# A change to a kernel

A Trainium2 kernel in raw Bass. Each change is traced through the code before it is run; then its result is given, and at the end why.

## The inputs

From the reference program:

~~~python
kernel_name = 'mk_flamingo_gated_d1_seqx_r8_b4b61e'
~~~

The reference program's inputs, by name, type and shape:

~~~text
x: float32 [16, 128, 128]
ctx_2048: float32 [16, 128, 256]
mask_BxS2_fk1: float32 [16, 128]
g_xattn: float32 [1]
g_ffn: float32 [1]
L0_xattn_W_src: float32 [256, 256]
L0_xattn_b_src: float32 [256]
L0_xattn_W_tgt: float32 [128, 128]
L0_xattn_b_tgt: float32 [128]
L0_xattn_W_out: float32 [128, 256]
L0_xattn_b_out: float32 [128]
L0_ffn_w1: float32 [8, 352, 128]
L0_ffn_w2: float32 [8, 128, 352]
L0_ffn_w3: float32 [8, 352, 128]
L0_ffn_new_w1: float32 [1, 352, 128]
L0_ffn_new_w2: float32 [1, 128, 352]
L0_ffn_new_w3: float32 [1, 352, 128]
L0_ffn_gate_weight: float32 [8, 128]
L0_ffn_new_gate_weight: float32 [1, 128]
L0_ffn_gate_bias: float32 [1]
~~~

## The kernel

This version passes the check below. Parts that the changes do not touch are left out, as marked.

~~~python
from contextlib import ExitStack
import concourse.bass as bass
from concourse import mybir
ALU = mybir.AluOpType
ACT = mybir.ActivationFunctionType
AX = mybir.AxisListType
F32 = mybir.dt.float32
BF16 = mybir.dt.bfloat16
I32 = mybir.dt.int32
P = 128
NB = 16
D = 128
FC = 2
H, HD = 8, 16
HP = 32
UN = 4
NG = NB // UN
GT = UN * P
NE, HID = 9, 352
CH = [(0, 128), (128, 128), (256, 96)]
NC = len(CH)
KH_POOL, KH_DVE = 2, 5
NT = 2 * NB + NE - 1
# ... lines 24 to 29 stand in the diff
LN_EPS = 1e-5
TOP_EPS = 1e-20
KNEE = 8.0
# ... lines 33 to 39 stand in the diff
    with ExitStack() as ctx:
        def sb(name, shape, dt=F32):
            return ctx.enter_context(nc.sbuf_tensor(name, shape, dt))
        def ps(name, shape):
            return ctx.enter_context(nc.psum_tensor(name, shape, F32))
        def sem(name):
            return ctx.enter_context(nc.semaphore(name))
        cst = sb("cst", [P, NCONST])
        at, part = 0, {}
# ... lines 49 to 51 left out
        ident, head_rows, low_first = part["ident"], part["head_rows"], part["low_first"]
        gates, tgates = sb("gates", [P, 2]), sb("tgates", [P, 2])
        w_src = sb("w_src", [P, FC, 2 * D])
        w_tgt = sb("w_tgt", [P, D])
        w_out, w_outg = sb("w_out", [P, 2, D]), sb("w_outg", [P, 2, D])
        b_key, b_qry = sb("b_key", [P, 1]), sb("b_qry", [P, 1])
# ... lines 58 to 66 stand in the diff
        xs = sb("xs", [P, NB, D])
# ... lines 68 to 74 stand in the diff
        vals = sb("vals", [P, NB, D])
        q_cur = sb("q_cur", [P, UN, P])
        v_cur = sb("v_cur", [P, UN, H, HP])
        mx = sb("mx", [P, 2, H])
        shifted, probs = sb("shifted", [P, 2, H, P]), sb("probs", [P, 2, H, P])
        probsT = sb("probsT", [P, 2, H, P])
# ... lines 81 to 103 stand in the diff
        yt = flat[1][:, 2 * NC * P:2 * NC * P + TR * D].rearrange("p (r d) -> p r d", r=TR)
        n13, n2 = NE * 2 * HID, NE * NC * D
# ... lines 106 to 110 left out
        ps_a, ps_b = ps("ps_a", [P, GT]), ps("ps_b", [P, GT])
        bank = [score_ps[:, i // 2, UN * (i % 2):UN * (i % 2) + UN, :] for i in range(4)]
        bank += [pt_ps[:, 0, :, :], pt_ps[:, 1, :, :]]
        bank = [b.rearrange("p a t -> p (a t)") for b in bank] + [ps_a[:, :], ps_b[:, :]]
# ... lines 115 to 121 stand in the diff
        st_out = sem("st_out")
        dve_chain, act_chain, pool_set = sem("dve_chain"), sem("act_chain"), sem("pool_set")
        scaled_w = sem("scaled_w")
        stats1, var1, rstd1, ln1 = sem("stats1"), sem("var1"), sem("rstd1"), sem("ln1")
        xn1_turned, xn1_copied = sem("xn1_turned"), sem("xn1_copied")
        v_mm, k_mm, q_mm, r_mm = sem("v_mm"), sem("k_mm"), sem("q_mm"), sem("r_mm")
        v_done, k_done, q_done, r_done = sem("v_done"), sem("k_done"), sem("q_done"), sem("r_done")
        kh_pool, kh_dve, kh_act, res_done, bias_set = sem("kh_pool"), sem("kh_dve"), sem("kh_act"), sem("res_done"), sem("bias_set")
        cur_set, scores, maxed, shift, prob = sem("cur_set"), sem("scores"), sem("maxed"), sem("shift"), sem("prob")
        pt_a, pt_b, pt_copied, pv, o_copied = sem("pt_a"), sem("pt_b"), sem("pt_copied"), sem("pv"), sem("o_copied")
# ... lines 132 to 155 stand in the diff
            return not isinstance(b, int) or b >= n
        def tile_turns(eng, step):
            for k in range(TR):
# ... lines 159 to 167 left out
        def _(sp):
            sp.dma_start(xs[:, 0:UN, :], x[0:UN].rearrange("b t d -> t b d")).then_inc(ld_x[0], 16)
            sp.dma_start(cst[:], consts).then_inc(ld_first, 16)
            sp.dma_start(w_src[:], w_srcT).then_inc(ld_first, 16)
            sp.dma_start(w_tgt[:], w_tgtT).then_inc(ld_first, 16)
            with sp.Fori(0, NG // 2) as i:
# ... lines 174 to 191 stand in the diff
            for g in range(NG):
                for c in range(2):
                    sp.dma_start(ys[:, c, g * UN:(g + 1) * UN, :], y_tok[:, c, g * UN:(g + 1) * UN, :]).then_inc(ld_y[g], 16)
# ... lines 195 to 199 left out
        def _(act):
# ... lines 201 to 218 left out
            with act.Fori(0, NG // 2) as i:
                for r in range(2):
# ... lines 221 to 223 left out
                    nc.scalar.copy(xn1T[:, r, :], ps_a[:, :]).then_inc(xn1_copied, 1)
                    act.wait_ge(k_done, j + 2)
                    for h in range(KH_DVE, H):
# ... lines 227 to 233 stand in the diff
                        act.wait_ge(pv, b - 1)
                    act.wait_ge(pt_a, b + 1)
                    nc.scalar.copy(probsT[:, q, 0:UN, :], pt_ps[:, 0, :, :]).then_inc(pt_copied, 1)
                    act.wait_ge(pt_b, b + 1)
                    nc.scalar.copy(probsT[:, q, UN:H, :], pt_ps[:, 1, :, :]).then_inc(pt_copied, 1)
# ... lines 239 to 245 stand in the diff
                    if after(b, 2):
                        act.wait_ge(o_mm, b - 1)
                    nc.scalar.copy(updT[:, r % 2, :], ps_b[:, 0:P]).then_inc(u_copied, 1)
                if on(k, 1):
                    b = k - 1
                    act.wait_ge(pv, b + 1)
                    if after(b, 2):
                        act.wait_ge(o_turned, b - 1)
                    nc.scalar.copy(oT[:, (r - 1) % 2, :, :], ps_a[:, 0:2 * P].rearrange("p (a t) -> p a t", a=2)).then_inc(o_copied, 1)
                if on(k, 0):
                    act.wait_ge(shift, k + 1)
# ... lines 257 to 274 stand in the diff
                if has(k, 1):
# ... lines 276 to 286 left out
                if has(k, 0):
# ... lines 288 to 290 left out
                    nc.scalar.copy(xgT[:, r % 2, :], bank[6][:, 0:P]).then_inc(x_copied, 1)
            tile_turns(act, tile)
        @block.gpsimd
# ... lines 294 to 308 stand in the diff
                nc.gpsimd.tensor_tensor(rs1[:, here], ve1[:, here], minus_half[:], ALU.pow).then_inc(rstd1, 1)
            with pool.Fori(0, NG // 2) as i:
                for r in range(2):
                    j = i * 2 + r
                    pool.wait_ge(k_done, j + 2)
                    for h in range(KH_POOL):
                        last = nc.gpsimd.tensor_tensor(kheads[:, h, bass.ds(j * GT, GT)], kT[:, r, :],
                                                       head_rows[:, h:h + 1].to_broadcast([P, GT]), ALU.mult)
                    last.then_inc(kh_pool, 1)
# ... lines 318 to 324 stand in the diff
                    nc.gpsimd.tensor_copy(q_cur[:, r, :], qT[:, bass.ds(k * P, P)])
# ... lines 326 to 355 stand in the diff
                        pool.wait_ge(ids_copied, NT)
                    pool.indirect_dma_start(y_rows[:, :], bass.IndirectOffsetOnAxis(ap=ids[:, place:place + 1], axis=0), yt[:, place, :], None,
                                            bounds_check=last_row, oob_is_err=False).then_inc(st_y[place], 16)
            tile_turns(pool, tile)
        @block.vector
        def _(dve):
            links = [0]
            def link(ins):
                links[0] += 1
# ... lines 365 to 373 stand in the diff
                    nc.vector.bn_stats(st1[:, b, :], xs[:, b, :]).then_inc(stats1, 1)
                dve.wait_ge(stats1, (j + 1) * UN)
                for b in range(j * UN, (j + 1) * UN):
                    last = nc.vector.bn_aggr(mv1[:, b, :], st1[:, b, :])
# ... lines 378 to 380 left out
            with dve.Fori(0, NG // 2) as i:
                for r in range(2):
# ... lines 383 to 401 left out
                    for h in range(KH_POOL, KH_DVE):
                        last = nc.vector.tensor_scalar(kheads[:, h, bass.ds(j * GT, GT)], kT[:, r, :], head_rows[:, h:h + 1], None, ALU.mult)
                    last.then_inc(kh_dve, 1)
                    dve.wait_ge(q_mm, j + 1)
                    nc.vector.scalar_tensor_tensor(qT[:, cols], bank[2], b_qry[:, 0:1], mask_b[:, cols], ALU.add, ALU.mult).then_inc(q_done, 1)
                    dve.wait_ge(r_mm, j + 3)
# ... lines 408 to 415 stand in the diff
                    turned = ps_b[:, 0:2 * P].rearrange("p (h c) -> p h c", h=H)
                    nc.vector.reciprocal(rden[:, q, :], turned[:, :, HD]).then_inc(rdened, 1)
                    dve.wait_ge(rdened, b + 1)
                    if after(b, 2):
                        dve.wait_ge(u_turned, b - 1)
                    nc.vector.tensor_tensor(upd[:, q, :].rearrange("p (h d) -> p h d", h=H), turned[:, :, 0:HD],
                                            rden[:, q, :].unsqueeze(2).to_broadcast([P, H, HD]), ALU.mult).then_inc(normed, 1)
# ... lines 423 to 431 stand in the diff
                    dve.wait_ge(scores, k + 1)
                    nc.vector.tensor_reduce(mx[:, q, :], score_ps[:, q, :, :], AX.X, ALU.max).then_inc(maxed, 1)
                    dve.wait_ge(maxed, k + 1)
                    if after(k, 2):
# ... lines 436 to 441 stand in the diff
                    dve.wait_ge(o_mm, b + 1)
                    if after(b, 2):
                        dve.wait_ge(ln2, b - 1)
                    nc.vector.tensor_tensor(x2[:, q, :], ps_b[:, 2 * P:3 * P], here, ALU.add).then_inc(x2_done, 1)
                    dve.wait_ge(x2_done, b * 3 + 1)
                    nc.vector.bn_stats(st2[:, q, :], x2[:, q, :]).then_inc(x2_done, 1)
                    dve.wait_ge(x2_done, b * 3 + 2)
                    nc.vector.tensor_scalar(here, x2[:, q, :], 1.0, None, ALU.mult).then_inc(x2_kept, 1)
# ... lines 450 to 512 stand in the diff
                if has(k, 2):
# ... lines 514 to 526 left out
                if has(k, 2):
                    t, place = k - 2, (r - 2) % TR
                    turn = i if r >= 2 else i - 1
# ... lines 530 to 535 stand in the diff
                here = slice(g * UN, (g + 1) * UN)
# ... lines 537 to 541 left out
        def _(pe):
            pe.wait_ge(ld_first, 3 * 16)
            pe.wait_ge(scaled_w, 1)
            with pe.Fori(0, NG // 2) as i:
                for r in range(2):
# ... lines 547 to 560 left out
                    for b in range(UN):
                        last = nc.tensor.transpose(ps_a[:, b * P:(b + 1) * P], xn1[:, r, b, :], ident)
# ... lines 563 to 565 left out
                    nc.tensor.matmul(bank[2], w_tgt[:], xn1T[:, r, :], start=True, stop=True).then_inc(q_mm, 1)
                    pe.wait_ge(r_done, j + 1)
# ... lines 568 to 574 stand in the diff
                    if after(k, 2):
                        pe.wait_ge(shift, k - 1)
                    for half in range(2):
                        dst = score_ps[:, q, half * UN:(half + 1) * UN, :]
                        nc.tensor.matmul(dst, q_cur[:, r, :], kheads[:, half * UN:(half + 1) * UN, bass.ds(k * P, P)], start=True, stop=False)
                        last = nc.tensor.matmul(dst, share[:], bias_b[:, bass.ds(k * P, P)].unsqueeze(1).to_broadcast([P, UN, P]),
# ... lines 581 to 590 left out
                if on(k, 1):
                    b, q = k - 1, (r - 1) % 2
                    pe.wait_ge(prob, b + 1)
                    for half, done in enumerate((pt_a, pt_b)):
                        if after(b, 1):
                            pe.wait_ge(pt_copied, b * 2 - 1 + half)
                        for h in range(UN):
                            last = nc.tensor.transpose(pt_ps[:, half, h, :], probs[:, q, half * UN + h, :], ident)
                        last.then_inc(done, 1)
                if on(k, 3):
                    b, q = k - 3, (r - 3) % 2
                    pe.wait_ge(ln2, b + 1)
# ... lines 603 to 609 stand in the diff
                    nc.tensor.transpose(ps_b[:, 0:P], upd[:, q, :], ident).then_inc(u_turned, 1)
                if on(k, 1):
                    b, q, place = k - 1, (r - 1) % 2, (r - 1) % UN
                    if after(b, 2):
                        pe.wait_ge(l_copied, b - 1)
                    for h in range(H):
                        pe.wait_ge(pt_copied, b * 2 + 1 + h // UN) if h % UN == 0 else None
                        row = HP * (h % UN)
                        last = nc.tensor.matmul(ps_a[row:row + HP, (h // UN) * P:(h // UN + 1) * P], v_cur[:, place, h, :], probsT[:, q, h, :],
# ... lines 619 to 649 stand in the diff
            loaded, carried = {}, pe.alloc_register("carried")
            def expert(t, at):
                if at not in loaded:
# ... lines 653 to 700 left out
def kernel(x, ctx_2048, mask_BxS2_fk1, g_xattn, g_ffn, L0_xattn_W_src, L0_xattn_b_src, L0_xattn_W_tgt, L0_xattn_b_tgt,
# ... lines 702 to 713 left out
    parts = {
        "ident": np.eye(P),
        "head_rows": np.arange(P)[:, None] // HD == np.arange(H),
        "low_first": np.arange(NE, 0, -1),
# ... lines 718 to 723 stand in the diff
    arrays = {
        "x": x,
        "ctxT": split(np.asarray(ctx_2048).reshape(NB * P, FC * P).T),
# ... lines 727 to 739 left out
        "gate_b": np.concatenate([np.zeros(NE - 1, np.float32), L0_ffn_gate_bias]),
    }
    arrays = {"in_" + k: np.ascontiguousarray(v) for k, v in arrays.items()}
# ... lines 743 to 749 stand in the diff
    return r.results[0]["out_0"]
~~~

## The check

Each version is built for the chip and then run in the instruction-level simulator with its race detector on. The run must end, and the outputs must be finite and agree with the reference within bounds. A version can fail by a data race, a semaphore race, a deadlock, NaN or inf, wrong values, a read of memory that it has not written, or a refusal by the build. The simulator fills memory that was never written with NaN and refuses most reads of bytes that still belong to an earlier tile.

## Change 1, to the kernel above

~~~diff
--- before.py
+++ after.py
@@ -24,6 +24,7 @@
 TR = 8
 RW = D + 2
 C_ID, C_WEIGHT = D, D + 1
+CAP = NB * P + P
 NOWHERE = 1 << 20
 SCALE = HD ** -0.5
 MASKED = -1.0e30
@@ -33,7 +34,8 @@
 FLOOR = -88.72
 STRETCH = 1024.0
 TAKEN = -1.0e6
-CONSTS = {"ident": P, "head_rows": H, "low_first": NE, "tile_first": NB, "experts_below": NE * NE, "tiles": NT, "rows_below": P}
+CONSTS = {"ident": P, "head_rows": H, "low_first": NE, "tile_first": NB, "experts_below": NE * NE, "tiles": NT, "rows_below": P,
+          "first_rows": NE, "first_ids": 2 * UN, "nowhere": 1}
 NCONST = sum(CONSTS.values())
 def build(nc, x, ctxT, mask, maskT, g2, consts, w_srcT, b_src, w_tgtT, b_tgt, w_outT, b_out,
           w13T, w2T, gateT, gate_b, x_rows, y_rows, out):
@@ -58,9 +60,7 @@
         b_val = sb("b_val", [P, D])
         b_res, b_resg = sb("b_res", [P, D]), sb("b_resg", [P, D])
         mask_t, live_t = sb("mask_t", [P, NB]), sb("live_t", [P, NB])
-        stage = sb("stage", [P, 2, NB, RW])
-        room = stage[:].rearrange("p c b w -> p (c b w)")
-        mask_b = room[:, 0:NB * P]
+        mask_b = sb("mask_b", [P, NB * P])
         bias_b = sb("bias_b", [P, NB * P], BF16)
         share = sb("share", [P, P], BF16)
         minus_half = sb("minus_half", [P, UN])
@@ -68,7 +68,7 @@
         st1, mv1 = sb("st1", [P, NB, 6]), sb("mv1", [P, NB, 2])
         ve1, rs1 = sb("ve1", [P, NB]), sb("rs1", [P, NB])
         xn1, xn1T = sb("xn1", [P, 2, UN, D]), sb("xn1T", [P, 2, GT])
-        ctx_r = room[:, NB * P:NB * P + 2 * FC * GT].rearrange("p (r f t) -> p r f t", r=2, f=FC)
+        ctx_r = sb("ctx_r", [P, 2, FC, GT])
         kT = sb("kT", [P, 2, GT])
         qT = sb("qT", [P, NB * P])
         kheads = sb("kheads", [P, H, NB * P])
@@ -81,23 +81,30 @@
         oT = sb("oT", [P, 2, 2, P])
         rden, upd, updT = sb("rden", [P, 2, H]), sb("upd", [P, 2, D]), sb("updT", [P, 2, P])
         st2, mv2, ve2, rs2 = sb("st2", [P, 2, 6]), sb("mv2", [P, 2, 2]), sb("ve2", [P, 2]), sb("rs2", [P, 2])
-        x2, xn2 = sb("x2", [P, 2, D]), sb("xn2", [P, 2, D])
-        xn2T = sb("xn2T", [P, NB * P])
+        x2, xn2 = sb("x2", [P, 2, D]), sb("xn2", [P, UN, D])
+        xn2T = sb("xn2T", [P, 2, P])
         gate_w, gate_bb = sb("gate_w", [P, NE]), sb("gate_bb", [P, NE])
-        lgT = qT[0:NE, :]
-        z, sig, key, pick = (sb(n, [P, NB, NE]) for n in ("z", "sig", "key", "pick"))
-        one, two, cw = (sb(n, [P, NB, NE]) for n in ("one", "two", "cw"))
-        both = sb("both", [P, NB, NE], BF16)
-        high = sb("high", [P, NB * NE + 1])
-        best, first, total = (sb(n, [P, NB]) for n in ("best", "first", "total"))
+        GZ = UN * NE
+        logits, sigs = sb("logits", [P, 2 * GZ + 1]), sb("sigs", [P, 2 * GZ + 1])
+        key, pick = sb("key", [P, UN, NE]), sb("pick", [P, UN, NE])
+        choices, chosen_of = sb("choices", [P, 2, UN, NE]), sb("chosen_of", [P, 2, UN, NE])
+        both = sb("both", [P, UN, NE], BF16)
+        best, first, total, sel_sig = sb("best", [P, UN]), sb("first", [P, UN]), sb("total", [P, UN]), sb("sel_sig", [P, 2, UN])
+        ranks = sb("ranks", [P, GZ + NE])
         rows_below, ones = sb("rows_below", [P, P], BF16), sb("ones", [P, P], BF16)
-        filled, below = sb("filled", [P, NE, NB]), sb("below", [P, NE, NE])
-        tiles_of, start, end, first_row = (sb(n, [P, NE]) for n in ("tiles_of", "start", "end", "first_row"))
-        slot_f, slot = sb("slot_f", [P, 2, NB]), sb("slot", [P, 2, NB], I32)
+        next_row = sb("next_row", [P, NE])
+        label, slot_f, slot = sb("label", [P, 2, UN, 2]), sb("slot_f", [P, 2, UN]), sb("slot", [P, 2, UN], I32)
+        stage = sb("stage", [P, 2, UN, RW])
+        pad_at = sb("pad_at", [1, NE], I32)
+        count, filled, below = sb("count", [1, NE]), sb("filled", [1, NE, NB]), sb("below", [1, NE, NE])
+        tiles_of, start, end, skip = (sb(n, [1, NE]) for n in ("tiles_of", "start", "end", "skip"))
+        skipped, row_f, row_of = sb("skipped", [1, NT, NE]), sb("row_f", [1, NT]), sb("row_of", [1, NT], I32)
+        ranked_row = sb("ranked_row", [P, UN, NE])
         passed, expert_f = sb("passed", [1, NT, NE]), sb("expert_f", [1, NT])
         expert_of = sb("expert_of", [1, NT], I32)
         pad_row = sb("pad_row", [P, RW])
-        xg, xgT, ids, no_id = sb("xg", [P, TR, RW]), sb("xgT", [P, 2, P]), sb("ids", [P, TR], I32), sb("no_id", [P, 1], I32)
+        ids_in = sb("ids_in", [P, TR], I32)
+        xg, xgT, ids, zero = sb("xg", [P, TR, RW]), sb("xgT", [P, 2, P]), sb("ids", [P, TR], I32), sb("zero", [P, 1], I32)
         flat = [t[:].rearrange("p a h t -> p (a h t)") for t in (shifted, probs)] + [kheads[:].rearrange("p h t -> p (h t)")]
         gated, hid = (flat[0][:, i * 2 * HID:(i + 1) * 2 * HID].rearrange("p (r h) -> p r h", r=2) for i in range(2))
         hidT = flat[1][:, 0:2 * NC * P].rearrange("p (r c t) -> p r c t", r=2, c=NC)
@@ -115,7 +122,8 @@
         ld_first, ld_out, ld_mask, ld_gate = (sem(n) for n in ("ld_first", "ld_out", "ld_mask", "ld_gate"))
         ld_x = [sem(f"ld_x{n}") for n in range(NG)]
         ld_ctx = [sem(f"ld_ctx{n}") for n in range(2)]
-        ld_w13, ld_w2, st_pad, st_rows = sem("ld_w13"), sem("ld_w2"), sem("st_pad"), sem("st_rows")
+        ld_w13, ld_w2, st_pad = sem("ld_w13"), sem("ld_w2"), sem("st_pad")
+        st_rows = [sem(f"st_rows{n}") for n in range(UN)]
         ld_tile = [sem(f"ld_tile{n}") for n in range(TR)]
         st_y = [sem(f"st_y{n}") for n in range(TR)]
         ld_y = [sem(f"ld_y{n}") for n in range(NG)]
@@ -132,24 +140,27 @@
         o_turned, rdened, normed, u_turned, u_copied = (sem(n) for n in ("o_turned", "rdened", "normed", "u_turned", "u_copied"))
         o_mm, x2_done, x2_kept, var2, rstd2, ln2, l_turned, l_copied = (sem(n) for n in (
             "o_mm", "x2_done", "x2_kept", "var2", "rstd2", "ln2", "l_turned", "l_copied"))
-        lg_mm, lg_copied, lg_turned, lg_biased, sig_exp = (sem(n) for n in (
-            "lg_mm", "lg_copied", "lg_turned", "lg_biased", "sig_exp"))
+        lg_mm, lg_kept, lg_ready, sig_exp, route_chain = (sem(n) for n in (
+            "lg_mm", "lg_kept", "lg_ready", "sig_exp", "route_chain"))
         ids_copied = sem("ids_copied")
-        pad_set, staged, ids_set, chosen, ranked, slots_set, table_set = (sem(n) for n in (
-            "pad_set", "staged", "ids_set", "chosen", "ranked", "slots_set", "table_set"))
+        pad_set, staged, chosen, ranked, ranks_kept, label_set, pads_known, rows_known, table_set = (sem(n) for n in (
+            "pad_set", "staged", "chosen", "ranked", "ranks_kept", "label_set", "pads_known", "rows_known", "table_set"))
         x_turned, x_copied, h1_mm, h3_mm, silu_done, hid_done = (sem(n) for n in (
             "x_turned", "x_copied", "h1_mm", "h3_mm", "silu_done", "hid_done"))
         ha_turned, hb_turned, ha_copied, hb_copied, y_mm, y_done, y_added = (sem(n) for n in (
             "ha_turned", "hb_turned", "ha_copied", "hb_copied", "y_mm", "y_done", "y_added"))
         block = ctx.enter_context(nc.Block())
         def turns(eng, step):
-            for k in range(UN):
-                step(k, k)
-            with eng.Fori(1, NG) as g:
+            for k in range(2 * UN):
+                step(k, k % UN, k // UN)
+            with eng.Fori(2, NG) as i:
                 for r in range(UN):
-                    step(g * UN + r, r)
-            for k in range(NB, NB + 3):
-                step(k, k % UN)
+                    step(i * UN + r, r, i)
+            for k in range(NB, NB + 8):
+                step(k, k % UN, k // UN)
+        def routed(k, i, lag):
+            group = i - lag
+            return group if not isinstance(k, int) or 0 <= group < NG else None
         def on(k, lag):
             return not isinstance(k, int) or 0 <= k - lag < NB
         def after(b, n):
@@ -174,18 +185,25 @@
                 for r in range(2):
                     sp.wait_ge(r_mm, i * 2 + r + 1)
                     sp.dma_start(ctx_r[:, r, :, :], ctxT[:, :, bass.ds((i * 2 + r) * GT, GT)]).then_inc(ld_ctx[r], 16)
-            sp.wait_ge(pad_set, 2)
-            sp.dma_start(x_rows.rearrange("(n p) w -> p n w", p=P), pad_row[:].unsqueeze(1).to_broadcast([P, NT, RW])).then_inc(st_pad, 16)
             sp.wait_ge(scores, NB)
             sp.dma_start(w13, w13T.rearrange("e p a b -> p e a b")).then_inc(ld_w13, 16)
             sp.dma_start(w2, w2T.rearrange("e p a b -> p e a b")).then_inc(ld_w2, 16)
-            sp.wait_ge(st_rows, 2 * NB * 16)
+            sp.wait_ge(pads_known, 1)
+            for e in range(NE):
+                at = sp.value_load(pad_at[0:1, e:e + 1], min_val=e * CAP, max_val=e * CAP + NB * P)
+                sp.dma_start(x_rows[bass.ds(at, P), :], pad_row[:]).then_inc(st_pad, 16)
+            sp.wait_ge(rows_known, 1)
+            sp.wait_ge(st_pad, NE * 16)
+            for p in range(UN):
+                sp.wait_ge(st_rows[p], NG * 32 + 16)
             for r in range(TR):
-                sp.dma_start(xg[:, r, :], x_rows[r * P:(r + 1) * P]).then_inc(ld_tile[r], 16)
+                row = sp.value_load(row_of[0:1, r:r + 1], min_val=0, max_val=NE * CAP)
+                sp.dma_start(xg[:, r, :], x_rows[bass.ds(row, P), :]).then_inc(ld_tile[r], 16)
             with sp.Fori(1, NT // TR) as i:
                 for r in range(TR):
                     sp.wait_ge(st_y[r], i * 16)
-                    sp.dma_start(xg[:, r, :], x_rows[bass.ds((i * TR + r) * P, P)]).then_inc(ld_tile[r], 16)
+                    row = sp.value_load(row_of[0:1, bass.ds(i * TR + r, 1)], min_val=0, max_val=NE * CAP)
+                    sp.dma_start(xg[:, r, :], x_rows[bass.ds(row, P), :]).then_inc(ld_tile[r], 16)
             for r in range(TR):
                 sp.wait_ge(st_y[r], (NT // TR) * 16)
             y_tok = y_rows.rearrange("(c b t) d -> t c b d", c=2, t=P)
@@ -227,7 +245,7 @@
                         last = nc.scalar.activation(kheads[:, h, bass.ds(j * GT, GT)], kT[:, r, :], ACT.Copy,
                                                     scale=head_rows[:, h:h + 1])
                     last.then_inc(kh_act, 1)
-            def step(k, r):
+            def step(k, r, i):
                 if on(k, 1):
                     b, q = k - 1, (r - 1) % 2
                     if after(b, 2):
@@ -239,7 +257,9 @@
                 if on(k, 3):
                     b = k - 3
                     act.wait_ge(l_turned, b + 1)
-                    nc.scalar.copy(xn2T[:, bass.ds(b * P, P)], ps_a[:, 0:P]).then_inc(l_copied, 1)
+                    if after(b, 2):
+                        act.wait_ge(lg_mm, b - 1)
+                    nc.scalar.copy(xn2T[:, (r - 3) % 2, :], ps_a[:, 0:P]).then_inc(l_copied, 1)
                 if on(k, 2):
                     b = k - 2
                     act.wait_ge(u_turned, b + 1)
@@ -257,18 +277,19 @@
                     if after(k, 2):
                         act.wait_ge(pt_b, k - 1)
                     nc.scalar.activation(probs[:, r % 2, :, :], shifted[:, r % 2, :, :], ACT.Exp, scale=SCALE).then_inc(prob, 1)
-                if on(k, 3):
-                    b = k - 3
+                if r == 2 and routed(k, i, 1) is not None:
+                    g = routed(k, i, 1)
+                    act.wait_ge(lg_ready, g + 1)
+                    if not isinstance(g, int) or g >= 1:
+                        act.wait_ge(label_set, g * UN - 2)
+                    nc.scalar.activation(sigs[:], logits[:], ACT.Exp, scale=-1.0).then_inc(sig_exp, 1)
+                if on(k, 6):
+                    b, place = k - 6, (r - 6) % UN
                     act.wait_ge(ln2, b + 1)
-                    nc.scalar.copy(stage[:, :, bass.ds(b, 1), 0:D].rearrange("p c o d -> p (c o) d"),
-                                   xn2[:, (r - 3) % 2, :].unsqueeze(1).to_broadcast([P, 2, D])).then_inc(staged, 1)
+                    g = i - 2 if r < 2 else i - 1
+                    act.wait_ge(st_rows[place], g * 32 + 16)
+                    nc.scalar.copy(stage[:, :, place, 0:D], xn2[:, place, :].unsqueeze(1).to_broadcast([P, 2, D])).then_inc(staged, 1)
             turns(act, step)
-            for g in range(NG):
-                act.wait_ge(lg_mm, g + 1)
-                nc.scalar.copy(lgT[:, g * GT:(g + 1) * GT], bank[g][0:NE, :]).then_inc(lg_copied, 1)
-            act.wait_ge(lg_biased, 2)
-            nc.scalar.activation(sig[:], z[:], ACT.Exp, scale=-1.0).then_inc(sig_exp, 1)
-            nc.scalar.activation(high[:], high[:], ACT.Exp, scale=-1.0).then_inc(sig_exp, 1)
             nc.scalar.preload_act_table(ACT.Silu)
             act.wait_ge(table_set, 1)
             def tile(k, r, i):
@@ -294,15 +315,19 @@
         def _(pool):
             nc.gpsimd.memset(minus_half[:], -0.5)
             nc.gpsimd.memset(share[:], 1.0 / P)
-            nc.gpsimd.memset(no_id[:], 0)
+            nc.gpsimd.memset(zero[:], 0)
             nc.gpsimd.memset(ones[:], 1.0)
             nc.gpsimd.memset(pad_row[:], 0.0).then_inc(pad_set, 1)
             pool.wait_ge(pad_set, 1)
-            nc.gpsimd.iota(pad_row[:, C_ID:C_ID + 1].bitcast(I32), pattern=[[0, 1]], base=NOWHERE, channel_multiplier=1).then_inc(pad_set, 1)
             nc.gpsimd.memset(v_cur[:], 0.0).then_inc(pool_set, 1)
             pool.wait_ge(pool_set, 1)
             pool.wait_ge(ld_first, 3 * 16)
             pool.wait_ge(scaled_w, 2)
+            nc.gpsimd.tensor_copy(pad_row[:, C_ID:C_ID + 1], part["nowhere"]).then_inc(pad_set, 1)
+            pool.wait_ge(pad_set, 2)
+            for p in range(UN):
+                first, n = NE * CAP + p * (P // UN), P // UN
+                pool.dma_start(x_rows[first:first + n], pad_row[p * n:(p + 1) * n]).then_inc(st_rows[p], 16)
             for j in range(NG):
                 here = slice(j * UN, (j + 1) * UN)
                 pool.wait_ge(var1, j + 1)
@@ -318,7 +343,7 @@
                     pool.wait_ge(r_done, j + 2)
                     here = xs[:, bass.ds(j * UN, UN), :]
                     nc.gpsimd.tensor_tensor(here, here, b_resg[:].unsqueeze(1).to_broadcast([P, UN, D]), ALU.add).then_inc(res_done, 1)
-            def step(k, r):
+            def step(k, r, i):
                 if on(k, 0):
                     if after(k, UN):
                         pool.wait_ge(pv, k - UN + 1)
@@ -326,30 +351,30 @@
                     nc.gpsimd.tensor_tensor(v_cur[:, r, :, 0:HD], vals[:, bass.ds(k, 1), :].rearrange("p o (h d) -> p (o h) d", h=H),
                                             mask_t[:, bass.ds(k, 1)].unsqueeze(1).to_broadcast([P, H, HD]), ALU.mult)
                     nc.gpsimd.tensor_copy(v_cur[:, r, :, HD:HD + 1], live_t[:, bass.ds(k, 1)].unsqueeze(1).to_broadcast([P, H, 1])).then_inc(cur_set, 1)
+                g = routed(k, i, 2) if r >= 1 else None
+                places = {1: (0,), 2: (1,), 3: (2, 3)}[r] if g is not None else ()
+                if places:
+                    pool.wait_ge(label_set, g * UN + places[-1] + 2)
                 if on(k, 3):
                     b, q = k - 3, (r - 3) % 2
                     pool.wait_ge(var2, b + 1)
                     nc.gpsimd.tensor_tensor(rs2[:, q:q + 1], ve2[:, q:q + 1], minus_half[:, 0:1], ALU.pow).then_inc(rstd2, 1)
+                for p in places:
+                    for c in range(2):
+                        pool.indirect_dma_start(x_rows[:, :], bass.IndirectOffsetOnAxis(ap=slot[:, c, p:p + 1], axis=0), stage[:, c, p, :], None,
+                                                bounds_check=last_slot, oob_is_err=False).then_inc(st_rows[p], 16)
             pool.wait_ge(v_done, NG + 1)
             pool.wait_ge(q_done, NG + 1)
             pool.wait_ge(bias_set, 2)
+            last_slot = pool.to_reg(NE * CAP - 1)
             turns(pool, step)
-            pool.wait_ge(staged, NB)
-            nc.gpsimd.iota(stage[:, :, :, C_ID:C_ID + 1].bitcast(I32).rearrange("p c b o -> p (c b o)"), pattern=[[P, 2 * NB]], base=0, channel_multiplier=1).then_inc(ids_set, 1)
-            pool.wait_ge(ids_set, 1)
-            pool.wait_ge(st_pad, 16)
-            pool.wait_ge(slots_set, 2)
-            for c in range(2):
-                for b in range(NB):
-                    pool.indirect_dma_start(x_rows[:, :], bass.IndirectOffsetOnAxis(ap=slot[:, c, b:b + 1], axis=0), stage[:, c, b, :], None,
-                                            bounds_check=NT * P - 1, oob_is_err=False).then_inc(st_rows, 16)
             last_row = pool.to_reg(2 * NB * P - 1)
             def tile(k, r, i):
                 if has(k, 0):
                     if has(k, 1):
                         pool.wait_ge(ids_copied, k)
                     pool.wait_ge(y_done, k + 1)
-                    nc.gpsimd.tensor_tensor(ids[:, r:r + 1], xg[:, r, C_ID:C_ID + 1].bitcast(I32), no_id[:], ALU.add).then_inc(ids_copied, 1)
+                    nc.gpsimd.tensor_tensor(ids[:, r:r + 1], ids_in[:, r:r + 1], zero[:], ALU.add).then_inc(ids_copied, 1)
                 if has(k, 1):
                     place = (r - 1) % TR
                     if isinstance(k, int) and k == NT:
@@ -365,9 +390,9 @@
                 ins.then_inc(dve_chain, 1)
                 dve.wait_ge(dve_chain, links[0])
             for s, places in ((v_done, 1), (k_done, 1), (q_done, 1), (r_done, 1), (xn1_copied, 1), (kh_pool, 2), (kh_act, 2),
-                              ):
+                              (label_set, 1)):
                 dve.sem_inc(s, places)
-            nc.vector.memset(high[:, NB * NE:NB * NE + 1], KNEE).then_inc(r_mm, 2)
+            nc.vector.memset(logits[:, 2 * GZ:2 * GZ + 1], KNEE).then_inc(r_mm, 2)
             for j in range(NG):
                 dve.wait_ge(ld_x[j], 16)
                 for b in range(j * UN, (j + 1) * UN):
@@ -408,8 +433,72 @@
                     nc.vector.tensor_tensor(xs[:, here, :], bank[3].rearrange("p (b d) -> p b d", b=UN), xs[:, here, :], ALU.add).then_inc(r_done, 1)
             nc.vector.tensor_scalar(bias_b[:], mask_b[:], 0.0, MASKED, ALU.is_equal, ALU.mult).then_inc(bias_set, 1)
             nc.vector.tensor_copy(rows_below[:], part["rows_below"])
+            nc.vector.tensor_copy(next_row[:], part["first_rows"])
+            nc.vector.tensor_copy(label[:, :, :, 0], part["first_ids"].rearrange("p (c b) -> p c b", c=2))
             nc.vector.tensor_scalar(live_t[:], mask_t[:], 0.0, None, ALU.not_equal).then_inc(bias_set, 1)
-            def step(k, r):
+            route_links = {}
+            LINKS = {"clamp": 1, "choose": 15, "place": 9}
+            def route_link(g, stage_name, ins):
+                route_links[stage_name] = route_links.get(stage_name, 0) + 1
+                before = sum(n for name, n in LINKS.items() if list(LINKS).index(name) < list(LINKS).index(stage_name))
+                ins.then_inc(route_chain, 1)
+                dve.wait_ge(route_chain, g * sum(LINKS.values()) + before + route_links[stage_name])
+            high = logits[:, GZ:2 * GZ].rearrange("p (b e) -> p b e", b=UN)
+            high_sig = sigs[:, GZ:2 * GZ].rearrange("p (b e) -> p b e", b=UN)
+            def wide(v):
+                return v[:].unsqueeze(2).to_broadcast([P, UN, NE])
+            def clamp(g):
+                route_links.clear()
+                dve.wait_ge(lg_kept, g * UN + UN)
+                z = logits[:, 0:GZ]
+                nc.vector.tensor_scalar(logits[:, GZ:2 * GZ], z, KNEE, None, ALU.max).then_inc(lg_ready, 1)
+                route_link(g, "clamp", nc.vector.tensor_scalar(key[:].rearrange("p b e -> p (b e)"), z, FLOOR, KNEE, ALU.max, ALU.min))
+                assert route_links["clamp"] == LINKS["clamp"]
+            def choose(g):
+                route_links.clear()
+                def then(ins):
+                    route_link(g, "choose", ins)
+                dve.wait_ge(sig_exp, g + 1)
+                then(nc.vector.tensor_scalar(sigs[:], sigs[:], 1.0, None, ALU.add))
+                then(nc.vector.reciprocal(sigs[:], sigs[:]))
+                then(nc.vector.tensor_scalar(high_sig, high_sig, sigs[:, 2 * GZ:2 * GZ + 1], STRETCH, ALU.subtract, ALU.mult))
+                then(nc.vector.tensor_tensor(key[:], key[:], high_sig, ALU.add))
+                for c in range(2):
+                    then(nc.vector.tensor_reduce(best[:], key[:], AX.X, ALU.max))
+                    then(nc.vector.tensor_tensor(pick[:], key[:], wide(best), ALU.is_equal))
+                    then(nc.vector.tensor_tensor(pick[:], pick[:], low_first.unsqueeze(1).to_broadcast([P, UN, NE]), ALU.mult))
+                    then(nc.vector.tensor_reduce(first[:], pick[:], AX.X, ALU.max))
+                    then(nc.vector.tensor_tensor(choices[:, c, :, :], pick[:], wide(first), ALU.is_equal))
+                    if c == 0:
+                        then(nc.vector.scalar_tensor_tensor(key[:], choices[:, c, :, :], TAKEN, key[:], ALU.mult, ALU.add))
+                assert route_links["choose"] == LINKS["choose"]
+                if not isinstance(g, int) or g >= 1:
+                    dve.wait_ge(ranked, g)
+                nc.vector.tensor_tensor(both[:], choices[:, 0, :, :], choices[:, 1, :, :], ALU.add).then_inc(chosen, 1)
+            def place_rows(g):
+                route_links.clear()
+                def then(ins):
+                    route_link(g, "place", ins)
+                def of_choices(v):
+                    return v.unsqueeze(1).to_broadcast([P, 2, GZ])
+                flat_choices, flat_of = (t[:].rearrange("p c b e -> p c (b e)") for t in (choices, chosen_of))
+                dve.wait_ge(chosen, g + 1)
+                dve.wait_ge(ranks_kept, g + 1)
+                dve.wait_ge(label_set, g * UN + 1)
+                then(nc.vector.tensor_tensor(flat_of, flat_choices, of_choices(sigs[:, 0:GZ]), ALU.mult))
+                then(nc.vector.tensor_reduce(sel_sig[:], chosen_of[:], AX.X, ALU.add))
+                then(nc.vector.tensor_tensor(total[:], sel_sig[:, 0, :], sel_sig[:, 1, :], ALU.add))
+                then(nc.vector.tensor_scalar(total[:], total[:], TOP_EPS, None, ALU.add))
+                then(nc.vector.reciprocal(total[:], total[:]))
+                then(nc.vector.tensor_scalar(total[:], total[:], tgates[:, 1:2], None, ALU.mult))
+                nc.vector.tensor_tensor(label[:, :, :, 1], sel_sig[:], total[:].unsqueeze(1).to_broadcast([P, 2, UN]), ALU.mult)
+                nc.vector.tensor_scalar(label[:, :, :, 0], label[:, :, :, 0], float(GT), None, ALU.add)
+                then(nc.vector.tensor_tensor(ranked_row[:], ranks[:, 0:GZ].rearrange("p (b e) -> p b e", b=UN), next_row[:].unsqueeze(1).to_broadcast([P, UN, NE]), ALU.add))
+                nc.vector.tensor_tensor(next_row[:], next_row[:], ranks[:, GZ:GZ + NE], ALU.add)
+                then(nc.vector.tensor_tensor(flat_of, flat_choices, of_choices(ranked_row[:].rearrange("p b e -> p (b e)")), ALU.mult))
+                then(nc.vector.tensor_reduce(slot_f[:], chosen_of[:], AX.X, ALU.add))
+                assert route_links["place"] == LINKS["place"]
+            def step(k, r, i):
                 if on(k, 2):
                     b, q = k - 2, r % 2
                     dve.wait_ge(o_turned, b + 1)
@@ -423,9 +512,9 @@
                 if on(k, 3):
                     b, q = k - 3, (r - 3) % 2
                     dve.wait_ge(rstd2, b + 1)
-                    if after(b, 2):
-                        dve.wait_ge(staged, b - 1)
-                    nc.vector.tensor_scalar(xn2[:, q, :], x2[:, q, :], mv2[:, q, 0:1], rs2[:, q:q + 1],
+                    if after(b, UN):
+                        dve.wait_ge(staged, b - UN + 1)
+                    nc.vector.tensor_scalar(xn2[:, (r - 3) % UN, :], x2[:, q, :], mv2[:, q, 0:1], rs2[:, q:q + 1],
                                             ALU.subtract, ALU.mult).then_inc(ln2, 1)
                 if on(k, 0):
                     q = r % 2
@@ -436,6 +525,20 @@
                         dve.wait_ge(prob, k - 1)
                     nc.vector.tensor_tensor(shifted[:, q, :, :], score_ps[:, q, :, :], mx[:, q, :].unsqueeze(2).to_broadcast([P, H, P]),
                                             ALU.subtract).then_inc(shift, 1)
+                if r == 3 and routed(k, i, 1) is not None:
+                    choose(routed(k, i, 1))
+                if r == 0 and routed(k, i, 2) is not None:
+                    place_rows(routed(k, i, 2))
+                if on(k, 3):
+                    b, place = k - 3, (r - 3) % UN
+                    dve.wait_ge(lg_mm, b + 1)
+                    if on(k, 2):
+                        dve.wait_ge(o_mm, k - 1)
+                    nc.vector.tensor_tensor(logits[:, place * NE:(place + 1) * NE], ps_b[:, 3 * P:3 * P + NE], gate_bb[:], ALU.add).then_inc(lg_kept, 1)
+                if r == 3 and routed(k, i, 1) is not None:
+                    g = routed(k, i, 1)
+                    dve.wait_ge(ranked, g + 1)
+                    nc.vector.tensor_copy(ranks[:], ps_b[:, 3 * P + NE:3 * P + NE + GZ + NE]).then_inc(ranks_kept, 1)
                 if on(k, 2):
                     b, q = k - 2, r % 2
                     here = xs[:, bass.ds(b, 1), :].rearrange("p o d -> p (o d)")
@@ -450,63 +553,33 @@
                     nc.vector.bn_aggr(mv2[:, q, :], st2[:, q, :]).then_inc(x2_done, 1)
                     dve.wait_ge(x2_done, b * 3 + 3)
                     nc.vector.tensor_scalar(ve2[:, q:q + 1], mv2[:, q, 1:2], LN_EPS, None, ALU.add).then_inc(var2, 1)
+                if r == 2 and routed(k, i, 1) is not None:
+                    clamp(routed(k, i, 1))
+                g = routed(k, i, 2) if r < 3 else None
+                places = {0: (0,), 1: (1,), 2: (2, 3)}[r] if g is not None else ()
+                for p in places:
+                    dve.wait_ge(staged, g * UN + p + 1)
+                    nc.vector.tensor_copy(stage[:, :, p, C_ID:C_ID + 2], label[:, :, p, :])
+                    nc.vector.tensor_copy(slot[:, :, p], slot_f[:, :, p]).then_inc(label_set, 1)
             dve.wait_ge(res_done, NG)
+            dve.wait_ge(ld_gate, 2 * 16)
             turns(dve, step)
-            dve.wait_ge(x2_kept, NB)
-            dve.wait_ge(ld_gate, 2 * 16)
-            dve.wait_ge(lg_turned, 1)
-            logits = bank[4][:, 0:NB * NE].rearrange("p (b e) -> p b e", b=NB)
-            high3 = high[:, 0:NB * NE].rearrange("p (b e) -> p b e", b=NB)
-            def wide(v):
-                return v[:].unsqueeze(2).to_broadcast([P, NB, NE])
-            nc.vector.tensor_tensor(z[:], logits, gate_bb[:].unsqueeze(1).to_broadcast([P, NB, NE]), ALU.add).then_inc(lg_biased, 1)
-            dve.wait_ge(lg_biased, 1)
-            nc.vector.tensor_scalar(high3, z[:], KNEE, None, ALU.max).then_inc(lg_biased, 1)
-            link(nc.vector.tensor_scalar(key[:], z[:], FLOOR, KNEE, ALU.max, ALU.min))
-            dve.wait_ge(sig_exp, 2)
-            nc.vector.tensor_scalar(sig[:], sig[:], 1.0, None, ALU.add)
-            link(nc.vector.tensor_scalar(high[:], high[:], 1.0, None, ALU.add))
-            nc.vector.reciprocal(sig[:], sig[:])
-            link(nc.vector.reciprocal(high[:], high[:]))
-            link(nc.vector.tensor_scalar(high3, high3, high[:, NB * NE:NB * NE + 1], STRETCH, ALU.subtract, ALU.mult))
-            link(nc.vector.tensor_tensor(key[:], key[:], high3, ALU.add))
-            for choice in (one, two):
-                link(nc.vector.tensor_reduce(best[:], key[:], AX.X, ALU.max))
-                link(nc.vector.tensor_tensor(pick[:], key[:], wide(best), ALU.is_equal))
-                link(nc.vector.tensor_tensor(pick[:], pick[:], low_first.unsqueeze(1).to_broadcast([P, NB, NE]), ALU.mult))
-                link(nc.vector.tensor_reduce(first[:], pick[:], AX.X, ALU.max))
-                link(nc.vector.tensor_tensor(choice[:], pick[:], wide(first), ALU.is_equal))
-                if choice is one:
-                    link(nc.vector.scalar_tensor_tensor(key[:], one[:], TAKEN, key[:], ALU.mult, ALU.add))
-            nc.vector.tensor_tensor(both[:], one[:], two[:], ALU.add).then_inc(chosen, 1)
-            dve.wait_ge(chosen, 1)
-            link(nc.vector.tensor_tensor(cw[:], both[:], sig[:], ALU.mult))
-            link(nc.vector.tensor_reduce(total[:], cw[:], AX.X, ALU.add))
-            link(nc.vector.tensor_scalar(total[:], total[:], TOP_EPS, None, ALU.add))
-            link(nc.vector.reciprocal(total[:], total[:]))
-            link(nc.vector.tensor_scalar(total[:], total[:], tgates[:, 1:2], None, ALU.mult))
-            link(nc.vector.tensor_tensor(cw[:], cw[:], wide(total), ALU.mult))
-            dve.wait_ge(staged, NB)
-            for c, choice in enumerate((one, two)):
-                link(nc.vector.tensor_tensor(pick[:], choice[:], cw[:], ALU.mult))
-                link(nc.vector.tensor_reduce(stage[:, c, :, C_WEIGHT], pick[:], AX.X, ALU.add))
-            dve.wait_ge(ranked, 2)
-            rank = bank[5][:, 0:NB * NE].rearrange("p (b e) -> p b e", b=NB)
-            link(nc.vector.tensor_tensor(filled[:], bank[6][:, 0:NE].unsqueeze(2).to_broadcast([P, NE, NB]),
-                                         part["tile_first"].unsqueeze(1).to_broadcast([P, NE, NB]), ALU.is_gt))
+            nc.vector.tensor_copy(pad_at[:], next_row[0:1]).then_inc(pads_known, 1)
+            link(nc.vector.tensor_tensor(count[:], next_row[0:1], part["first_rows"][0:1], ALU.subtract))
+            link(nc.vector.tensor_tensor(filled[:], count[:].unsqueeze(2).to_broadcast([1, NE, NB]),
+                                         part["tile_first"][0:1].unsqueeze(1).to_broadcast([1, NE, NB]), ALU.is_gt))
             link(nc.vector.tensor_reduce(tiles_of[:], filled[:], AX.X, ALU.add))
-            link(nc.vector.tensor_tensor(below[:], part["experts_below"].rearrange("p (e f) -> p e f", e=NE),
-                                         tiles_of[:].unsqueeze(1).to_broadcast([P, NE, NE]), ALU.mult))
+            nc.vector.tensor_scalar(skip[:], tiles_of[:], -float(P), float(CAP), ALU.mult, ALU.add)
+            link(nc.vector.tensor_tensor(below[:], part["experts_below"][0:1].rearrange("p (e f) -> p e f", e=NE),
+                                         tiles_of[:].unsqueeze(1).to_broadcast([1, NE, NE]), ALU.mult))
             link(nc.vector.tensor_reduce(start[:], below[:], AX.X, ALU.add))
-            nc.vector.tensor_tensor(end[:], start[:], tiles_of[:], ALU.add)
-            link(nc.vector.tensor_scalar(first_row[:], start[:], float(P), None, ALU.mult))
-            link(nc.vector.tensor_tensor(key[:], rank, first_row[:].unsqueeze(1).to_broadcast([P, NB, NE]), ALU.add))
-            for c, choice in enumerate((one, two)):
-                link(nc.vector.tensor_tensor(pick[:], choice[:], key[:], ALU.mult))
-                link(nc.vector.tensor_reduce(slot_f[:, c, :], pick[:], AX.X, ALU.add))
-                nc.vector.tensor_copy(slot[:, c, :], slot_f[:, c, :]).then_inc(slots_set, 1)
+            link(nc.vector.tensor_tensor(end[:], start[:], tiles_of[:], ALU.add))
             link(nc.vector.tensor_tensor(passed[:], part["tiles"][0:1].unsqueeze(2).to_broadcast([1, NT, NE]),
-                                         end[0:1].unsqueeze(1).to_broadcast([1, NT, NE]), ALU.is_ge))
+                                         end[:].unsqueeze(1).to_broadcast([1, NT, NE]), ALU.is_ge))
+            link(nc.vector.tensor_tensor(skipped[:], passed[:], skip[:].unsqueeze(1).to_broadcast([1, NT, NE]), ALU.mult))
+            link(nc.vector.tensor_reduce(row_f[:], skipped[:], AX.X, ALU.add))
+            link(nc.vector.scalar_tensor_tensor(row_f[:], part["tiles"][0:1], float(P), row_f[:], ALU.mult, ALU.add))
+            nc.vector.tensor_scalar(row_of[:], row_f[:], float(NE * CAP), None, ALU.min).then_inc(rows_known, 1)
             link(nc.vector.tensor_reduce(expert_f[:], passed[:], AX.X, ALU.add))
             nc.vector.tensor_scalar(expert_of[:], expert_f[:], NE - 1.0, None, ALU.min).then_inc(table_set, 1)
             def tile(k, r, i):
@@ -530,6 +603,7 @@
                     dve.wait_ge(y_mm, t + 1)
                     if not isinstance(k, int) or t >= TR:
                         dve.wait_ge(st_y[place], turn * 16)
+                    nc.vector.tensor_copy(ids_in[:, place:place + 1], xg[:, place, C_ID:C_ID + 1])
                     nc.vector.tensor_scalar(yt[:, place, :], bank[7][:, 0:D], xg[:, place, C_WEIGHT:C_WEIGHT + 1], None, ALU.mult).then_inc(y_done, 1)
             tile_turns(dve, tile)
             for g in range(NG):
@@ -568,7 +642,7 @@
                     for b in range(UN):
                         last = nc.tensor.matmul(bank[3][:, b * P:(b + 1) * P], xn1T[:, r, b * P:(b + 1) * P], w_outg[:, 0, :], start=True, stop=True)
                     last.then_inc(r_mm, 1)
-            def step(k, r):
+            def step(k, r, i):
                 if on(k, 0):
                     q = r % 2
                     pe.wait_ge(cur_set, k + 1)
@@ -603,7 +677,7 @@
                     if isinstance(b, int) and b == NB - 1:
                         pass
                     pe.wait_ge(o_copied, b + 2) if on(k, 2) else None
-                    nc.tensor.transpose(ps_a[:, 0:P], xn2[:, q, :], ident).then_inc(l_turned, 1)
+                    nc.tensor.transpose(ps_a[:, 0:P], xn2[:, (r - 3) % UN, :], ident).then_inc(l_turned, 1)
                 if on(k, 2):
                     b, q = k - 2, r % 2
                     pe.wait_ge(normed, b + 1)
@@ -619,31 +693,31 @@
                                                 start=True, stop=True, tile_position=(0, row))
                     last.then_inc(pv, 1)
                 if on(k, 2):
+                    pe.wait_ge(u_copied, k - 1)
+                if on(k, 3):
+                    b, q = k - 3, (r - 3) % 2
+                    pe.wait_ge(l_copied, b + 1)
+                    if isinstance(k, int) and k > NB:
+                        pe.wait_ge(x2_done, min(k - 2, NB) * 3 - 2)
+                    nc.tensor.matmul(ps_b[:, 3 * P:3 * P + NE], xn2T[:, q, :], gate_w[:], start=True, stop=True).then_inc(lg_mm, 1)
+                if r == 3 and routed(k, i, 1) is not None:
+                    pe.wait_ge(chosen, routed(k, i, 1) + 1)
+                    sel, at = both[:].rearrange("p b e -> p (b e)"), 3 * P + NE
+                    nc.tensor.matmul(ps_b[:, at:at + GZ], rows_below[:], sel, start=True, stop=False, skip_group_check=True)
+                    for n in range(1, UN):
+                        nc.tensor.matmul(ps_b[:, at + n * NE:at + GZ], ones[:], sel[:, 0:(UN - n) * NE], start=False, stop=(n == UN - 1), skip_group_check=True)
+                    for b in range(UN):
+                        last = nc.tensor.matmul(ps_b[:, at + GZ:at + GZ + NE], ones[:], both[:, b, :], start=(b == 0), stop=(b == UN - 1), skip_group_check=True)
+                    last.then_inc(ranked, 1)
+                if on(k, 2):
                     b, q = k - 2, r % 2
-                    pe.wait_ge(u_copied, b + 1)
                     nc.tensor.matmul(ps_b[:, 2 * P:3 * P], updT[:, q, :], w_outg[:, 1, :], start=True, stop=True).then_inc(o_mm, 1)
             pe.wait_ge(kh_pool, NG + 2)
             pe.wait_ge(kh_dve, NG)
             pe.wait_ge(kh_act, NG + 2)
             pe.wait_ge(bias_set, 2)
+            pe.wait_ge(ld_gate, 2 * 16)
             turns(pe, step)
-            pe.wait_ge(ld_gate, 2 * 16)
-            pe.wait_ge(l_copied, NB)
-            for g in range(NG):
-                nc.tensor.matmul(bank[g][0:NE, :], gate_w[:], xn2T[:, g * GT:(g + 1) * GT], start=True, stop=True).then_inc(lg_mm, 1)
-            pe.wait_ge(lg_copied, NG)
-            for b in range(NB):
-                last = nc.tensor.transpose(bank[4][:, b * NE:(b + 1) * NE], lgT[:, b * P:(b + 1) * P], ident[0:NE, 0:NE])
-            last.then_inc(lg_turned, 1)
-            pe.wait_ge(chosen, 1)
-            sel = both[:].rearrange("p b e -> p (b e)")
-            nc.tensor.matmul(bank[5][:, 0:NB * NE], rows_below[:], sel, start=True, stop=False, skip_group_check=True)
-            for n in range(1, NB):
-                last = nc.tensor.matmul(bank[5][:, n * NE:NB * NE], ones[:], sel[:, 0:(NB - n) * NE], start=False, stop=(n == NB - 1), skip_group_check=True)
-            last.then_inc(ranked, 1)
-            for b in range(NB):
-                last = nc.tensor.matmul(bank[6][:, 0:NE], ones[:], both[:, b, :], start=(b == 0), stop=(b == NB - 1))
-            last.then_inc(ranked, 1)
             pe.wait_ge(table_set, 1)
             pe.wait_ge(ld_w13, 16)
             pe.wait_ge(ld_w2, 16)
@@ -718,6 +792,9 @@
         "tile_first": np.arange(NB) * P,
         "experts_below": (np.arange(NE)[None, :] < np.arange(NE)[:, None]).reshape(-1),
         "tiles": np.arange(NT),
+        "first_rows": np.arange(NE) * CAP,
+        "first_ids": (np.arange(2)[:, None] * NB * P + np.arange(UN) * P).reshape(1, -1) + np.arange(P)[:, None] - GT,
+        "nowhere": NOWHERE + np.arange(P)[:, None],
         "rows_below": np.arange(P)[:, None] < np.arange(P)[None, :],
     }
     consts = np.concatenate([np.broadcast_to(parts[n], (P, w)) for n, w in CONSTS.items()], axis=1).astype(np.float32)
@@ -743,7 +820,7 @@
     nc = bacc.Bacc("TRN2", target_bir_lowering=False, num_devices=1)
     args = [nc.dram_tensor(k, v.shape, mybir.dt.from_np(v.dtype), kind="ExternalInput").ap() for k, v in arrays.items()]
     out = nc.dram_tensor("out_0", (NB, P, D), F32, kind="ExternalOutput").ap()
-    x_rows = nc.dram_tensor("x_rows", (NT * P, RW), F32).ap()
+    x_rows = nc.dram_tensor("x_rows", (NE * CAP + P, RW), F32).ap()
     y_rows = nc.dram_tensor("y_rows", (2 * NB * P, D), F32).ap()
     build(nc, *args, x_rows, y_rows, out)
     r = run_bass_kernel_spmd(nc, [arrays], core_ids=[0])
~~~

### Trace

1. Hunks in order.
 - Constants: `CAP = NB*P+P` = 2176; consts gain `first_rows` (9), `first_ids` (8), `nowhere` (1).
 - Buffers: `mask_b` and `ctx_r` become own tensors; `stage` shrinks to UN blocks, `xn2` grows to UN, `xn2T` shrinks to 2; routing buffers become per group.
 - Semaphores: `st_rows` splits in four; `lg_kept`, `lg_ready`, `route_chain`, `ranks_kept`, `label_set`, `pads_known`, `rows_known` are new.
 - `turns`: 8 printed steps, a loop for groups 2 and 3, then k = 16..23.
 - SP: nine pad DMAs at loaded rows; tile loads at loaded rows.
 - ACT: double-buffered `xn2T`, group exp, staging at lag 6.
 - Pool: fallback tile at row NE*CAP, scatters inside the steps, `ids_in`.
 - DVE: clamp, choose, place, label, the final table. PE: gate and rank matmuls in `ps_b`.
 - Host: constants and `x_rows` of NE*CAP+P rows.

2. Space. The old `stage` held 2*16*130*4 = 16640 bytes. Now `stage` is 4160, `mask_b` 8192 and `ctx_r` 8192, growth 3904. `xn2T` gives back 7168, `xn2` adds 1024, and the [P,NB,NE] buffers shrink to a quarter. `skipped` adds 1440 bytes. Net use falls. PSUM gains no tensor: `ps_b` is 512 columns, and ranks end at 384+9+36+9 = 438.

3. Does `route_chain` count correctly? Clamp has 1 link; choose has 4+6+5 = 15; place has 6+1+2 = 9. The asserts agree. Execution order is clamp(g) at i=g+1 r=2, choose(g) at r=3, place(g) at i=g+2 r=0, clamp(g+1) at i=g+2 r=2. Hence 25 per group in sequence, as the wait formula has it.

4. Can the clamp see all logits? At k=4g+6, b=k-3=4g+3, so `lg_kept` is 4g+4 in that same DVE step, and clamp comes at its end. ACT waits `lg_ready` g+1 near the end of its step; the DVE work before clamp needs only ACT's earlier `u_copied`. At r=3, choose waits `sig_exp` before DVE overwrites logits place 0. The `KNEE` column is set by the opening memset. Exp for g≥1 waits `label_set` 4g-2: initial 1, plus 4(g-1), plus place 0 of group g-1 gives exactly 4g-2, produced at DVE r=0 after `place_rows` read `sigs`. No cycle.

5. Staging. ACT stages b=k-6. At k=6 (r=2,i=1) b=0, group 0, wait `st_rows[0]` 16: the fallback DMA only. At k=10 b=4, group 1, wait 48; Pool scattered place 0 of group 0 at k=9. At k=12 b=6, place 2, wait 48; Pool scattered places 2 and 3 at k=11. At k=21 b=15, group 3, wait 112, scattered at k=19. Is 48 reachable by other increments? The next pair on that semaphore needs `label_set`, which needs `staged`, which needs this wait. So every wait is on the full total issued.

6. Labels. DVE at r=0 waits `staged` 4g+1, produced at ACT k=4g+6, before k=4g+8. At r=2 place 3 was staged at k=4g+9. Pool at r=1,2,3 waits 4g+2, 4g+3, 4g+5, matching initial 1 plus places done. These come from the previous DVE step, so the Pool wait before `rstd2` does not hold up the DVE step that needs it. `slot` and the stage tail are rewritten only after the next `staged`, which follows the scatter's completion.

7. `xn2`: DVE b≥4 waits `staged` b-3, given at ACT step b+2; the DVE is at step b+3. PE's transpose of b-4 is behind an earlier `lg_mm` wait on the DVE. `xn2T`: ACT waits `lg_mm` b-1 before reuse of its half. Both hold.

8. Does `ps_b` collide? The skill's PSUM page makes same-bank access by two engines an error. Before the gate matmul PE has waited `ln2` b+1 (x2 read of b done, and the previous logits read, earlier on the DVE), `normed`, and `u_copied` k-1. DVE reads logits only after `lg_mm` and `o_mm` k-1, so PE's last write of the step is complete. At r=3, PE waits `chosen`, which DVE raises before its logits wait: no deadlock. At k=18 no `o_mm` exists, and the `x2_done` 46 wait matches block 15's first increment. At k=19 DVE waits `ranked` 4 and PE has nothing after it until `table_set`. The o-transposes' guard at step k is left out; they must follow the x2 read, and that read sits after the logits and ranks reads in the DVE queue.

9. Accumulation flags. Each `start=True` clears the bank's bits. The rank group is rows_below over 36 columns, then three `start=False` adds, uninterrupted; the total group then clears bits and adds only in its own 9 columns. Gate and output matmuls are single. Nothing resumes an interrupted sum.

10. Rows. `next_row` starts at e*2176 and gains group totals after `ranked_row` reads it. With at most 2048 rows per expert, slot < (e+1)*CAP. `at+P` ≤ (e+1)*CAP. For tile t of expert e, row = 128t + e*CAP - 128*start = e*CAP+128(t-start). Past the last tile the value is ≥19584, cut to 19584, where the four 32-row fallback DMAs wrote. Are partial-tile tails written? The pad covers count..count+127. All read rows are written, and `st_pad` 144 and `st_rows` 144 each are waited first.

11. Pads and last scatters are not ordered with each other: SP waits only `pads_known`. Do they share bytes? Scatter rows stay below the final `next_row`, pad rows begin there, and the CAP gap keeps experts apart. A detector working on actual bytes sees none; one treating the scatter as all of `x_rows` would object. The parallel scatters of the earlier version covered the same tensor unordered too, which suggests, without proving, actual bytes.

12. Ids. `first_ids` starts at -512 and gains 512 before use, so group 0 gives c*2048+b*128+p. All values, 1048576+p included, are exact in fp32. `label` and `next_row` updates carry no link, yet later linked instructions complete before their next read. `ids_in` is written before the `y_done` instruction; Pool waits `y_done`, and reuse waits `st_y`. Pad weight is 0 from the memset. `ld_gate` is now waited before the steps on both DVE and PE; its issue is left out, but the printed SP part after the loops does not hold it.

13. Weighing: counts, banks and addresses close. The riskiest new access is the pad DMA beside in-flight scatters, closed by `x_rows[bass.ds(at, P), :]` starting at the final `next_row`. Smaller doubts are the left-out transpose guard and SP register use. Forecast: it passes.

Verdict before the run: it passes the check (chance of passing: 77 in 100).

### Result

The version passed the check.

## Why change 1 passed

A near version failed with a data race:

~~~text
PsumBankConflict: PSUM bank conflict (core 0): DVE READ(ps_b) and the earlier PE WRITE(ps_b) both use PSUM bank 7, partitions 0-31, and nothing orders them: the earlier instruction is PE instruction #150 and engine DVE is only synchronized with PE instructions through #149.
Prior Instruction I-2878 :  PE Matmult out=[dt.float32@ps_b_set+256:[[512, 128], [1, 128]]] in=[dt.float32@w_outg_set+128:[[256, 128], [1, 128]], dt.float32@updT_set+128:[[256, 128], [1, 128]]] start_tensor_calc=True stop_tensor_calc=True tile_size=(128, 128) tile_position=(0, 0)  update:S[o_mm]++1
[cut]
~~~

From that version to this one (the hunks that bear on the fault; 5 others are left out):

~~~diff
--- before.py
+++ after.py
@@ -531,4 +533,6 @@
                     b, place = k - 3, (r - 3) % UN
                     dve.wait_ge(lg_mm, b + 1)
+                    if on(k, 2):
+                        dve.wait_ge(o_mm, k - 1)
                     nc.vector.tensor_tensor(logits[:, place * NE:(place + 1) * NE], ps_b[:, 3 * P:3 * P + NE], gate_bb[:], ALU.add).then_inc(lg_kept, 1)
                 if r == 3 and routed(k, i, 1) is not None:
~~~

The easiest place to break is PSUM bank 7, `ps_b`. In one step PE writes gate logits to columns `3 * P:3 * P + NE`, then the block output to `2 * P:3 * P`, and without a further wait DVE can read the logits while that second write is in flight. The rule, from the message and the Trainium skill's PSUM page, is that two engines must be ordered per bank and quadrant, whatever the columns. `dve.wait_ge(lg_mm, b + 1)` orders only the gate matmul and the PE instructions before it. The later matmul, `ps_b[:, 2 * P:3 * P]` with `.then_inc(o_mm, 1)`, needs its own wait. With b = k-2 it makes `o_mm` reach k-1, exactly what `dve.wait_ge(o_mm, k - 1)` asks under `on(k, 2)`.

The near version lacks those two lines. Its message names the PE Matmult that updates `o_mm`, reading `updT` and `w_outg`, and a DVE read of `ps_b` synchronized only through the PE instruction just before. The cut text leaves the DVE operand unnamed; the logits read is likely the one. The ranks read follows it on DVE, and since the output matmul comes after the rank matmuls on PE, the same wait covers it.

The near version also differs in 5 hunks that are not printed here; its run stopped at the bank conflict, so it shows nothing about them.

On a chip. No chip run of this version is shown, and a pass in the simulator leaves that open.

The trace in hindsight. The forecast was right. Step 8 decided it: it names the bank rule and the wait on `o_mm` k-1 before the logits read, the very line the near version lacks. Step 13 ranks the pad DMA as the riskiest access instead. Step 7 is right: `staged` b-3 is block b-4, staged at ACT step (b-4)+6 = b+2, before the DVE's step b+3. Step 4 is false where it says that the DVE work before the clamp needs only ACT's earlier `u_copied`: that work also waits `lg_mm`, whose matmul follows `pe.wait_ge(l_copied, b + 1)`. ACT gives `l_copied` before the exp of the same step too, so its conclusion of no cycle stands. Step 8 rests partly on the left-out transpose guards, and step 12 on the left-out issue of the `ld_gate` loads. Step 11 guessed at how the detector treats indirect scatters; the pass shows that this checker did not object to them here, not how it tracks them, and it settles the step 13 doubt about SP's value loads.

To carry over. When a new matmul and its reader move into a PSUM bank that another matmul of the same step also writes, check that the reader waits for every PE write to that bank and quadrant that may be in flight, not only for the one whose columns it reads.
